# A change to a kernel

A Trainium2 kernel in Tile. Each change is traced through the code before it is run; then its result is given, and at the end why.

## The inputs

The reference program's inputs, by name, type and shape:

~~~text
x: float32 [4096, 256]
adj: float32 [4096, 4096]
L0_gnn_W: float32 [256, 256]
L0_gnn_b: float32 [256]
L0_gnn_a: float32 [8, 64]
L1_gnn_weight: float32 [256, 256]
L1_gnn_bias: float32 [256]
L2_gnn_W1: float32 [64, 256]
L2_gnn_W2: float32 [64, 64]
L2_gnn_W3: float32 [64, 256]
L2_gnn_U1: float32 [2, 256, 256]
L2_gnn_U2: float32 [2, 256, 256]
L2_gnn_ln_g: float32 [256]
L2_gnn_ln_b: float32 [256]
L3_gnn_W: float32 [512, 256]
L3_gnn_b: float32 [256]
~~~

## The kernel

This version passes the check below. Parts that the changes do not touch are left out, as marked.

~~~python
import math
from contextlib import ExitStack
import concourse.bass as bass
import concourse.tile as tile
from concourse import mybir
from concourse._compat import with_exitstack
from concourse.masks import make_identity
F32 = mybir.dt.float32
I32 = mybir.dt.int32
F32R = mybir.dt.float32r
BF16 = mybir.dt.bfloat16
FP8 = mybir.dt.float8e4
U8 = mybir.dt.uint8
# ... lines 14 to 18 left out
PSUM = bass.MemoryType.PSUM
DRAM = bass.MemoryType.DRAM
P = 128
# ... lines 22 to 36 left out
class Net:
    def __init__(self, ctx, tc, args, out):
        self.ctx, self.tc, self.nc, self.out = ctx, tc, tc.nc, out
        self.__dict__.update(args)
        self.N, self.D = self.x.shape
        self.NB = self.N // P
        assert self.D == 256 and self.N % 1024 == 0 and self.N <= 4096
        self.rows = lambda a: a.rearrange("(b p) d -> p b d", p=P)
    def constants(self):
        nc = self.nc
        pool = self.ctx.enter_context(self.tc.tile_pool(name="const", bufs=1))
        self.ident = pool.tile([P, P], F32, name="ident")
# ... lines 49 to 72 left out
    def transposed(self, psum, pool, src, name, bufs=2, out=None):
# ... lines 74 to 77 left out
        for c in range(2):
            ps = psum.tile([P, 512], F32, name="ps_tp")
# ... lines 80 to 92 left out
    def split(self, dst, src):
        self.nc.scalar.copy(dst[:, 0, :], src)
        self.nc.vector.tensor_sub(dst[:, 1, :], src, dst[:, 0, :].bitcast(F32))
    def open_x(self):
        pool = self.ctx.enter_context(self.tc.tile_pool(name="x", bufs=1, side="right"))
        self.X = pool.tile([P, self.NB, self.D], F32, name="X")
    def open_split(self):
        pool = self.ctx.enter_context(self.tc.tile_pool(name="split", bufs=1))
        self.XD = pool.tile([P, self.NB, 2, self.D], F32R, name="XD")
    def out_space(self):
        pool = self.ctx.enter_context(self.tc.tile_pool(name="xos", bufs=1, space=DRAM))
        self.xo = pool.tile([self.NB, P, 2, self.D], F32, name="xo")
        self.xd = pool.tile([self.NB, P, 2, self.D], F32, name="xd")
    def adj_space(self):
        N, NB = self.N, self.NB
        pool = self.ctx.enter_context(self.tc.tile_pool(name="adjs", bufs=1, space=DRAM))
        self.IT = min(1024, N)
        self.nad = pool.tile([N // self.IT, P, NB, self.IT], U8, name="nad")
        self.adjs = pool.tile([self.NB, P, self.NB, P], F32, name="adjs")
    def keep(self, pool, a, b, g, G=8):
        nc = self.nc
        to = self.adjs[b, :, g * G:(g + 1) * G, :]
        k = b - g * G
        if not 0 <= k < G:
            nc.sync.dma_start(to, a.bitcast(F32))
            return
        own = pool.tile([P, P], F32R, name="adj_own")
        nc.gpsimd.tensor_add(own, a[:, k, :].bitcast(F32), self.ident)
        nc.sync.dma_start(to[:, k, :], own.bitcast(F32))
        for part in (slice(0, k), slice(k + 1, G)):
            if part.start < part.stop:
                nc.sync.dma_start(to[:, part, :], a[:, part, :].bitcast(F32))
    def adj_product(self, pool, ps, b, rhs, bufs=3, G=4):
        nc = self.nc
        for g in range(self.NB // G):
            a = pool.tile([P, G, P], F32R, name="adj_piece", bufs=bufs)
            nc.sync.dma_start(a.bitcast(F32), self.adjs[bass.ds(b, 1), :, g * G:(g + 1) * G, :].rearrange("o p g i -> (o p) g i"))
            for k in range(G):
                jc = g * G + k
                nc.tensor.matmul(ps, a[:, k, :], rhs(jc).rearrange("p s d -> p (s d)"),
                                 start=(jc == 0), stop=(jc == self.NB - 1))
            yield
    def bytes_of(self, pool, b, G=8):
        nas = []
        for g in range(self.NB // G):
            na = pool.tile([P, G, self.IT], U8, name="na", bufs=2 * (self.NB // G))
# ... lines 139 to 149 stand in the diff
            edges = nas[g][:, :, at:at + P].bitcast(FP8)
            if g % 2:
                nc.scalar.mul(a, edges, 2.0 ** 5)
            else:
                nc.vector.tensor_scalar_mul(a, edges, 2.0 ** 5)
            pieces.append(a)
        return pieces
    def layer0(self):
        nc, tc, NB, D, N = self.nc, self.tc, self.NB, self.D, self.N
        H, C = 8, 32
        C1 = C + 1
        IT = min(1024, N)
        Q = IT // P
        keep = self.ctx.enter_context(tc.tile_pool(name="l0k", bufs=1, space=DRAM))
        self.fits = keep.tile([1, 1], I32, name="fits")
        with ExitStack() as ctx:
            pool = ctx.enter_context(tc.tile_pool(name="l0", bufs=1))
            dram = ctx.enter_context(tc.tile_pool(name="l0d", bufs=1, space=DRAM))
            both = pool.tile([P, NB, 2, H], F32, name="both")
            lp, lc = both[:, :, 0, :], both[:, :, 1, :]
            nlc = pool.tile([P, NB, H], F32, name="nlc")
            fac = pool.tile([P, 4, NB, H], F32, name="fac")
            lpd = dram.tile([H, N], F32, name="lpd")
            def row_logits(t, h, it):
                nc.gpsimd.dma_start(t, bass.AP(tensor=lpd.tensor, offset=lpd.offset + h * N + it * IT, ap=[[0, P], [1, IT]]))
                return t
            first = pool.tile([P, IT], F32, name="lpb0")
            nad = self.nad
# ... lines 178 to 180 left out
            self.sums0(both, nlc, fac, lpd, nad, zd, gmd, lambda: row_logits(first, 0, 0))
            self.open_x()
            self.load1()
            X, xr = self.X, self.rows(self.x)
            gp = ctx.enter_context(tc.tile_pool(name="l0gm", bufs=1))
            work = ctx.enter_context(tc.tile_pool(name="l0w", bufs=2))
            psum = ctx.enter_context(tc.tile_pool(name="l0ps", bufs=2, space=PSUM))
            K = 4
            gm = gp.tile([P, NB, H // 2, 6 * C1], BF16, name="gm")
            na = gp.tile([P, NB, IT], U8, name="na")
            later = []
            per_head = Q // 2 // (H // 2)
            for half in range(2):
                for it in range(N // IT):
                    i0 = it * Q
                    for g in range(NB // K):
                        nc.sync.dma_start(na[:, g * K:(g + 1) * K], nad[it, :, g * K:(g + 1) * K, :])
                        if it == 0:
                            nc.sync.dma_start(gm[:, g * K:(g + 1) * K], gmd[half, :, g * K:(g + 1) * K])
                    if half:
                        nc.sync.dma_start(X[:, i0:i0 + Q, :], xr[:, i0:i0 + Q, :])
# ... lines 202 to 263 left out
        with self.tc.If(self.nc.values_load(self.fits, min_val=0, max_val=1) == 0):
            self.general0()
    def factors0(self, wp, ps, both, nlc, fac):
        nc, NB = self.nc, self.NB
# ... lines 268 to 273 left out
        pt = ps.tile([P, 512], F32, name="ps_tp")
# ... lines 275 to 281 left out
        pb = ps.tile([P, 512], F32, name="ps_tp")
        nc.tensor.matmul(pb[:, :3 * H], one, diag, start=True, stop=True)
        big = wp.tile([P, 3, H], F32, name="big")
# ... lines 285 to 303 left out
    def sums0(self, both, nlc, fac, lpd, nad, zd, gmd, then):
        nc, tc, NB, D, N = self.nc, self.tc, self.NB, self.D, self.N
# ... lines 306 to 308 left out
        IT = min(1024, N)
        with ExitStack() as ctx:
            wp = ctx.enter_context(tc.tile_pool(name="l0a", bufs=1))
            work = ctx.enter_context(tc.tile_pool(name="l0aw", bufs=2))
            pre = ctx.enter_context(ExitStack())
            ps = pre.enter_context(tc.tile_pool(name="l0aps", bufs=1, space=PSUM))
# ... lines 315 to 338 left out
            for b in range(0, NB, 2):
# ... lines 340 to 360 left out
                pl = ps.tile([P, 512], F32, name="ps_tp")
# ... lines 362 to 406 left out
            G = 4
            for b in range(0, NB, 2):
                it, i = divmod(b * P, IT)
# ... lines 410 to 441 left out
    def general0(self):
        nc, tc, NB, D, X = self.nc, self.tc, self.NB, self.D, self.X
        H, C = 8, 32
        C1 = C + 1
        IT = 512
        Q = IT // P
        G = min(8, NB)
        with ExitStack() as ctx:
# ... lines 450 to 458 left out
            with ExitStack() as pre:
                wp = pre.enter_context(tc.tile_pool(name="l0pre", bufs=1))
                ps = pre.enter_context(tc.tile_pool(name="l0ps", bufs=2, space=PSUM))
# ... lines 462 to 488 left out
            ep = ctx.enter_context(tc.tile_pool(name="l0e", bufs=2))
# ... lines 490 to 493 left out
            with tc.For_i(0, NB, Q) as i0:
# ... lines 495 to 545 left out
                def attend(h, bc, e0):
                    po = ps_o.tile([C1, IT], F32, name="po")
                    for g in range(NB // 2):
                        e1 = ep.tile([P, 2, IT], F32, name="e1", bufs=3)
                        e2 = ep.tile([P, 2, IT], F32, name="e2", bufs=2)
# ... lines 551 to 576 left out
                ahead = largest(0)
                for h in range(H):
                    now, ahead = ahead, (largest(h + 1) if h + 1 < H else None)
                    attend(h, *now)
                xs = X[:, bass.ds(i0, Q), :]
# ... lines 582 to 584 left out
    def load1(self):
        self.ctx1 = ExitStack()
        pool = self.pool1 = self.ctx1.enter_context(self.tc.tile_pool(name="l1", bufs=1, side="right"))
        self.weight1, self.bias1 = self.load_w(pool, self.w1, "w1"), self.load_row(pool, self.b1, "bias1")
    def layer1(self):
        nc, tc, NB, D, X = self.nc, self.tc, self.NB, self.D, self.X
        with self.ctx1 as ctx:
            pool, w1, bias, dg = self.pool1, self.weight1, self.bias1, self.diagr
            work = ctx.enter_context(tc.tile_pool(name="l1w", bufs=2))
            psum = ctx.enter_context(tc.tile_pool(name="l1ps", bufs=2, space=PSUM))
            XD = self.XD
            for g in range(NB // 4):
                xT = self.transposed(psum, work, X[:, 4 * g:4 * g + 4, :], "xT")
                for q in range(4):
                    ps = psum.tile([P, 512], F32, name="ps_sup")
                    for c in range(2):
                        nc.tensor.matmul(ps[:, :D], xT[:, c, q * P:(q + 1) * P], w1[:, c, :],
                                         start=(c == 0), stop=(c == 1))
                    self.split(XD[:, 4 * g + q], ps[:, :D])
            pd = psum.tile([P, 512], F32, name="ps_sup")
            for jc in range(NB):
                nc.tensor.matmul(pd, dg[:, jc:jc + 1].to_broadcast([P, P]), XD[:, jc].rearrange("p s d -> p (s d)"),
                                 start=(jc == 0), stop=(jc == NB - 1))
            row = pool.tile([P, D], F32, name="row1")
            nc.vector.tensor_add(row, pd[:, :D], bias)
            nc.vector.tensor_add(row, row, pd[:, D:])
            nas = []
            ahead = self.adj_pieces(work, nas, 0)
            for b in range(NB):
                ps = psum.tile([P, 512], F32, name="ps_adj")
                now, ahead = ahead, None
                for g, a in enumerate(now):
                    self.keep(work, a, b, g)
                    for k in range(8):
                        jc = g * 8 + k
                        nc.tensor.matmul(ps, a[:, k, :], XD[:, jc].rearrange("p s d -> p (s d)"),
                                         start=(jc == 0), stop=(jc == NB - 1))
                if b + 1 < NB:
                    ahead = self.adj_pieces(work, nas, b + 1)
                xb = X[:, b:b + 1, :]
                nc.vector.tensor_add(xb[:, 0], xb[:, 0], ps[:, :D])
                nc.vector.tensor_add(xb[:, 0], xb[:, 0], ps[:, D:])
                nc.vector.tensor_add(xb[:, 0], xb[:, 0], row)
                self.layernorm(work, xb, xb)
                nc.gpsimd.dma_start(self.xd[b, :, 0, :], xb[:, 0])
    def layer2(self):
        nc, tc, NB, D, X, N = self.nc, self.tc, self.NB, self.D, self.X, self.N
# ... lines 632 to 646 stand in the diff
            w1 = pre[:A, 320:576].rearrange("p (c m) -> p c m", c=2)
            for t, w in ((aw1, self.aw1t), (aw3, self.aw3t)):
                nc.scalar.dma_start(t, w.rearrange("(c p) m -> p c m", p=P))
            nc.scalar.dma_start(aw2, self.aw2t)
            for c in range(2):
                pt = psum.tile([P, 512], F32, name="ps_tp")
                nc.tensor.transpose(pt[:A, :P], aw1[:, c, :], self.ident)
                nc.scalar.copy(w1[:, c, :], pt[:A, :P])
            for c in range(2):
                pt = psum.tile([P, 512], F32, name="ps_tp")
# ... lines 657 to 661 left out
            nc.vector.tensor_scalar_add(rdeg, self.deg, 1.0)
            nc.vector.reciprocal(rdeg, rdeg)
            start = pool.tile([P, 2], I32, name="start")
            nc.vector.memset(start[:, 0:1], LEAST_BITS)
# ... lines 666 to 672 stand in the diff
                nc.vector.memset(cs[:, i:i + 1], v)
            spread = pool.tile([P, NB], F32, name="spread")
            hvar = pool.tile([P, NB], F32, name="hvar")
            rsp = pool.tile([P, NB], F32, name="rsp")
# ... lines 677 to 679 left out
            above = pool.tile([P, NB], F32, name="above")
# ... lines 681 to 683 left out
            M = N // 256
            T = N // 512
            tin = pool.tile([P, NB, T], BF16, name="tin")
            tto = pool.tile([P, NB, T], BF16, name="tto")
            qd = dram.tile([P, 2, N], F32, name="qd")
# ... lines 689 to 692 left out
            xtd = dram.tile([NB, P, 2, D], F32, name="xtd")
            rowd = dram.tile([1, NB + 1], I32, name="rowd")
            XD = self.XD
            def at(b):
                return bass.ds(b, 1)
            def held(step, b, n):
                src = X if step else es[1].rearrange("p (b d) -> p b d", d=D)
                b = b if step else b % 16
                return src[:, b:b + n, :].rearrange("p q (c m) -> p q c m", c=2)
            def keys(step, src):
                ws, _, qs = es
# ... lines 704 to 708 left out
                sums = kept[A:A + 1, 400:528].rearrange("p (s m) -> p s m", s=2)
                qps = [t[A:, c:c + 1024].rearrange("p (s m) -> p s m", s=2) for t, c in ((kept, 1024), (ws, 3072))]
                for s in range(2):
                    nc.vector.tensor_copy(id2[:, s, :], self.ident[:A, :A])
                nc.vector.tensor_copy(mom1[:, :A], self.ident[:A, :A])
                nc.vector.memset(kr[:, :, A:A + 1], 1.0)
                for g in range(NB // 4):
                    yield
                    xT = held(step, 4 * g, 4)
                    pl = psum.tile([P, 2, 512], F32, name="ps_logit", bufs=2)
                    for c in range(2):
                        for q in range(4):
                            nc.tensor.transpose(pl[:, c, q * P:(q + 1) * P], src[:, 4 * g + q, c * P:(c + 1) * P], self.ident)
                    nc.scalar.copy(xT.rearrange("p q c m -> p c q m"), pl.rearrange("p c (q m) -> p c q m", q=4))
                    cols = slice(g * 512, (g + 1) * 512)
                    pk = psum.tile([P, 512], F32, name="ps_tp")
# ... lines 725 to 728 left out
                    nc.scalar.copy(qs[A:, cols], pk[A:, :])
                    qp = qps[g % 2]
                    nc.scalar.copy(qp[:, 0].bitcast(F32R), pk[A:, :])
                    nc.vector.tensor_sub(qp[:, 1].bitcast(F32R), qs[A:, cols], qp[:, 0])
                    pr = psum.tile([P, 512], F32, name="ps_tp")
                    for q in range(4):
                        nc.tensor.transpose(pr[:, q * A:(q + 1) * A], qs[:A, g * 512 + q * P:g * 512 + (q + 1) * P],
                                            self.ident[:A, :A])
# ... lines 737 to 740 left out
                pm = ps1.tile([P, 512], F32, name="ps_r")
                for b in range(NB):
                    nc.tensor.matmul(pm[:A + 1, :A + 1], kr[:, b, :], kr[:, b, :], start=(b == 0), stop=(b == NB - 1))
                nc.vector.tensor_scalar_mul(mom1[:, A:], pm[:A, :A + 1], 1.0 / N)
                nc.vector.tensor_copy(sums[:, 0], pm[A:A + 1, :A])
                nc.vector.tensor_scalar_mul(sums[:, 1], sums[:, 0], -1.0 / N / N)
                pc = psum.tile([P, 512], F32, name="ps_tp")
                nc.tensor.matmul(pc[:, :2 * A + 1], id2.rearrange("p s m -> p (s m)"), mom1, start=True, stop=True)
                nc.vector.tensor_copy(mom, pc[:, :2 * A + 1])
                for c in range(N // 1024):
# ... lines 751 to 753 left out
                    nc.scalar.copy(kT[:A, cols], kc)
                    nc.vector.tensor_sub(kT[A:, cols], kc, kT[:A, cols].bitcast(F32))
                pc = psum.tile([P, 512], F32, name="ps_tp")
                nc.tensor.matmul(pc[:A, :A], sums[:, 0], sums[:, 1], start=True, stop=True)
                nc.vector.tensor_add(mom1[:, A:2 * A], mom1[:, A:2 * A], pc[:A, :A])
                pc = psum.tile([P, 512], F32, name="ps_tp")
# ... lines 760 to 762 left out
            def spreads(step, mom, qs, qg):
                for g in range(NB // 4):
                    pg = psum.tile([P, 512], F32, name="ps_tp")
# ... lines 766 to 771 left out
                    nc.scalar.copy(t, pg[:, :, :A])
                    nc.vector.tensor_mul(t, t, pg[:, :, A:])
                    nc.vector.tensor_reduce(hvar[:, 4 * g:4 * g + 4], t, AX.X, ALU.add)
                nc.vector.tensor_scalar_max(hvar, hvar, 1e-6)
                nc.scalar.activation(lnr, hvar, AF.Ln)
                nc.scalar.activation(spread, lnr, AF.Exp, scale=0.5)
                nc.scalar.activation(rsp, lnr, AF.Exp, scale=-0.5)
                nc.scalar.activation(lnr, lnr, AF.Identity, scale=0.5, bias=cs[:, 0:1])
                if step == 0:
                    nc.vector.tensor_scalar(hvar, hvar, 0.5, -0.7, op0=ALU.mult, op1=ALU.add)
                    nc.vector.tensor_scalar_add(qsp, spread, QUANTILE[-1])
                else:
                    nc.vector.tensor_scalar_mul(hvar, hvar, -0.5)
                    nc.vector.tensor_mul(hvar, hvar, rsp)
                    nc.vector.tensor_scalar(qsp, spread, CENTRAL[2], CENTRAL[3], op0=ALU.mult, op1=ALU.add)
            def product(q, out, **exp):
                e2 = out.rearrange("p (c n) -> p c n", n=1024)
                for c in range(HALF // 512):
                    pl = psum.tile([P, 2, 512], F32, name="ps_logit", bufs=2)
                    for s in range(2):
                        for t in range(2):
                            nc.tensor.matmul(pl[:, s, :], q[:, t, :], kT[:, (2 * c + s) * 512:(2 * c + s + 1) * 512],
                                             start=(t == 0), stop=(t == 1))
                    to = e2[:, c]
                    if exp:
                        nc.scalar.activation(to, pl.rearrange("p s n -> p (s n)"), AF.Exp, accum_out=exp["sums"][:, c:c + 1])
                    else:
                        nc.scalar.copy(to, pl.rearrange("p s n -> p (s n)"))
                    yield
            def small(name, n=1, bufs=1):
                return work.tile([P, n], F32, name=name, bufs=bufs)
            def fma(out, x, scale, bias, func=AF.Identity):
                nc.scalar.activation(out, x, func, scale=scale, bias=bias)
                return out
            def evaluate(name, e, c, bufs=1):
                S = small(name, bufs=bufs)
                junk = work.tile([P, N], BF16, name="v", bufs=1)
                nc.vector.scalar_tensor_tensor(junk, e, c, e, op0=ALU.is_ge, op1=ALU.mult, accum_out=S)
                return S
            def queries(b):
                q = work.tile([P, 2, P], F32R, name="q", bufs=2)
                nc.sync.dma_start(q.bitcast(F32), qd[:, :, b * P:(b + 1) * P])
                return q
            def scores(b, q):
                zp = small("zp", HALF // 512, bufs=2)
                yield from product(q, es[b % 3][:, :N], sums=zp)
                zj = small("zj", HALF // 512)
                nc.scalar.activation(zj, zp, AF.Identity, accum_out=Zs[:, b:b + 1])
            def guessed(step, b):
                above = ABOVE[step]
                e = es[b % 3][:, :N]
                Z = Zs[:, b:b + 1]
                t = small("t")
                z = small("z")
                if step == 0:
                    nc.scalar.activation(t, Z, AF.Ln, scale=(1 - TOP_P) / N)
# ... lines 828 to 832 left out
                else:
                    nc.scalar.activation(t, Z, AF.Ln, scale=1 / N)
# ... lines 835 to 838 left out
                nc.scalar.activation(c1, z, AF.Exp, scale=spread[:, b:b + 1])
                nc1 = small("nc1")
                nc.scalar.mul(nc1, c1, -1.0)
                yield
# ... lines 843 to 849 left out
                def rest(k):
                    if k == 0:
                        nc.scalar.activation(z, z, AF.Square)
                        fma(ri, z, 0.5, lnr[:, b:b + 1], AF.Exp)
# ... lines 854 to 865 left out
                if b < 2:
                    for k in range(4):
                        rest(k)
                    junk = work.tile([P, N], BF16, name="v", bufs=1)
                    nc.vector.scalar_tensor_tensor(junk, e, c1, e, op0=ALU.is_ge, op1=ALU.mult, accum_out=S1)
                else:
                    fs = small("fs", 4)
                    for s in range(2):
                        for i, f in ((0, AF.Relu), (2, AF.Sign)):
                            ja = work.tile([P, HALF], U8, name="ja", bufs=1)
                            nc.scalar.activation(ja, e[:, s * HALF:(s + 1) * HALF], f, bias=nc1,
                                                 accum_out=fs[:, i + s:i + s + 1])
# ... lines 878 to 904 left out
            def nucleus(step, b, c, low, far, thr, pm=None, gw=None, sq=None):
                e = es[b % 3][:, :N]
                Z = Zs[:, b:b + 1]
# ... lines 908 to 921 left out
                for s in range(2):
                    v = work.tile([P, HALF], F32, name="v", bufs=1)
                    ec = e[:, s * HALF:(s + 1) * HALF]
                    nc.vector.scalar_tensor_tensor(v, ec, hi, ec, op0=ALU.is_lt, op1=ALU.mult,
                                                   accum_out=sb[:, s:s + 1])
# ... lines 927 to 929 left out
                    yield
                c8 = cand.rearrange("p (j k) -> p j k", k=8)
                nc.vector.tensor_reduce(hids[:, b:b + 1], c8[:, :, 7], AX.X, ALU.max)
# ... lines 933 to 940 left out
                yield
# ... lines 942 to 949 left out
                nc.vector.tensor_reduce(cut, tmp, AX.X, ALU.max)
                kept = small("kept", TOPS, 1)
                nc.vector.tensor_scalar(kept, bef[:, :TOPS], thr, None, op0=ALU.is_lt)
                nc.vector.scalar_tensor_tensor(tmp, top, cut, kept, op0=ALU.is_equal, op1=ALU.mult, accum_out=K)
                r = small("inv", bufs=3)
                nc.vector.tensor_mul(tmp, kept, bef[:, 1:])
                nc.vector.tensor_reduce(r, tmp, AX.X, ALU.max)
# ... lines 957 to 961 left out
                nc.vector.tensor_reduce(nxt, tmp, AX.X, ALU.min)
                nc.vector.tensor_tensor(nxt, nxt, hi, ALU.min)
                nc.vector.tensor_scalar(rest, cand, cut, None, op0=ALU.is_equal)
                with nc.allow_low_precision(reason="counts up to 16"):
                    nc.vector.tensor_reduce(tin[:, b, :], rest.rearrange("p (j k) -> p j k", k=16), AX.X, ALU.add)
# ... lines 967 to 971 left out
                yield
                for j in range(T):
                    ec = e[:, j * 512:(j + 1) * 512]
                    nc.vector.scalar_tensor_tensor(ec, ec, edge[:, j:j + 1], ec, op0=ALU.is_ge, op1=ALU.mult)
                return r
            def reload(src, a, b):
# ... lines 978 to 984 stand in the diff
                            e2, Z = exact_scores(b)
                            r2 = exact_nucleus(e2, Z)
                            if step == 1:
                                finish(b, whole(closing(b, attention(e2), r2, bases(b))))
                            else:
                                store(b, attention(e2), r2)
                    with tc.If(nc.values_load(row[:, NB - 1:NB], min_val=0, max_val=1) == 0):
                        if step == 1:
                            e2, Z = exact_scores(NB - 1)
                            r2 = exact_nucleus(e2, Z)
                            nc.scalar.mul(h[:, 0], attention(e2)[:, :D], r2)
                        else:
# ... lines 997 to 1003 stand in the diff
                nc.vector.tensor_scalar(tmp, Zs, 1e30, None, op0=ALU.is_lt)
                nc.vector.scalar_tensor_tensor(ok, Zs, 1e-20, tmp, op0=ALU.is_gt, op1=ALU.mult)
                nc.vector.scalar_tensor_tensor(ok, cuts, 0.0, ok, op0=ALU.is_gt, op1=ALU.mult)
# ... lines 1007 to 1012 left out
                nc.vector.tensor_sub(tin, tto, tin)
                flat = lambda t: t.rearrange("p b m -> p (b m)")
                nc.vector.tensor_scalar(flat(tto), flat(tto), 0.0, None, op0=ALU.is_gt)
# ... lines 1016 to 1021 stand in the diff
                nc.vector.tensor_reduce(each, pt[:NB, :P], AX.X, ALU.min)
                pt = psum.tile([P, 512], F32, name="ps_tp")
                nc.tensor.transpose(pt[:1, :NB], each, self.ident[:NB, :NB])
                row = work.tile([1, NB + 1], I32, name="row", bufs=1)
                nc.vector.tensor_copy(row[:, :NB], pt[:1, :NB])
                nc.vector.tensor_reduce(row[:, NB:], pt[:1, :NB], AX.X, ALU.min)
                nc.sync.dma_start(rowd, row)
                return rowd
            def exact_scores(b, e=None):
                q = work.tile([P, 2, P], F32R, name="q", bufs=2)
                nc.sync.dma_start(q.bitcast(F32), qd[:, :, bass.ds(b * P, P)])
                if e is None:
                    e = es[(NB - 2) % 3][:, :N]
                whole(product(q, e))
                nb = work.tile([P, 1], F32, name="nb", bufs=1)
                nc.vector.tensor_reduce(nb, e, AX.X, ALU.max)
                nc.vector.tensor_scalar(nb, nb, -1.0, LOG_LIFT, op0=ALU.mult, op1=ALU.add)
                Z = work.tile([P, 1], F32, name="Z", bufs=1)
                nc.scalar.activation(e, e, AF.Exp, bias=nb, accum_out=Z)
                return e, Z
            def exact_nucleus(e, Z):
                CH = 1024
                thr = work.tile([P, 1], F32, name="thr", bufs=1)
                nc.vector.tensor_scalar_mul(thr, Z, TOP_P)
                junk = work.tile([P, N], BF16, name="v", bufs=1)
                t, cand = start[:, 0:1], start[:, 1:2]
                for bit in range(FREE_BITS - 1, -1, -1):
                    S = work.tile([P, 1], F32, name="S", bufs=1)
                    nc.vector.scalar_tensor_tensor(junk, e, cand.bitcast(F32), e, op0=ALU.is_ge, op1=ALU.mult,
                                                   accum_out=S)
# ... lines 1052 to 1060 left out
                S = work.tile([P, 1], F32, name="S", bufs=1)
                nc.vector.scalar_tensor_tensor(junk, e, tf, e, op0=ALU.is_gt, op1=ALU.mult, accum_out=S)
# ... lines 1063 to 1067 left out
                sums = work.tile([P, N // CH], F32, name="sums", bufs=1)
                before = -1.0
                for c in range(N // CH):
# ... lines 1071 to 1080 left out
                    nc.vector.scalar_tensor_tensor(ec, eq, lim[:, 1:2], ec, op0=ALU.mult, op1=ALU.add,
                                                   accum_out=sums[:, c:c + 1])
                r = work.tile([P, 1], F32, name="r", bufs=1)
                nc.vector.tensor_reduce(r, sums, AX.X, ALU.add)
# ... lines 1085 to 1087 left out
            def turn(e, g):
                pt = psum.tile([P, 512], F32, name="ps_tp")
                for k in range(4):
                    jc = 4 * g + k
                    nc.tensor.transpose(pt[:, k * P:(k + 1) * P], e[:, jc * P:(jc + 1) * P], self.ident)
# ... lines 1093 to 1101 left out
                pa = ps1.tile([P, 512], F32, name="ps_a")
# ... lines 1103 to 1106 left out
                pr = ps1.tile([P, 512], F32, name="ps_r")
# ... lines 1108 to 1147 left out
            def result(steps):
                try:
                    next(steps)
                except StopIteration as end:
                    return end.value
            def whole(steps):
                while True:
                    try:
                        next(steps)
                    except StopIteration as end:
                        return end.value
# ... lines 1159 to 1169 left out
            def bank():
                return psum.tile([P, 512], F32, name="ps_tp")
            def project(step, b):
                two = slice(b, b + 2)
                rows = lambda t: t.rearrange("b p d -> p b d")
                pl = psum.tile([P, 2, 512], F32, name="ps_logit", bufs=2)
# ... lines 1176 to 1186 left out
                for q in range(2):
                    for c in range(2):
                        nc.tensor.matmul(pl[:, q, :], xT[:, q, c, :], wt[:, c].rearrange("p k m -> p (k m)"),
                                         start=(c == 0), stop=(c == 1))
                xb = work.tile([P, 2, D], F32, name="xb", bufs=2)
                if step == 0:
                    nc.scalar.copy(XD[:, two, 0, :], pl[:, :, :D])
                    nc.scalar.copy(xb, pl[:, :, D:])
                    nc.vector.tensor_sub(XD[:, two, 1, :], pl[:, :, :D], XD[:, two, 0, :].bitcast(F32))
                    nc.scalar.dma_start(rows(pd[two]), xb)
                    xs = work.tile([P, 2, D], F32, name="part", bufs=1)
                    nc.gpsimd.tensor_add(xs, X[:, two, :], affine.unsqueeze(1).to_broadcast([P, 2, D]))
                    nc.gpsimd.dma_start(rows(xd[two, :, 1, :]), xs)
                else:
                    nc.sync.dma_start(xb, rows(xd[two, :, 0, :]))
                    nc.scalar.copy(X[:, two, :], pl[:, :, :D])
                    xs = work.tile([P, 2, D], F32, name="part", bufs=1)
                    nc.scalar.copy(xs, pl[:, :, D:])
# ... lines 1205 to 1210 left out
            def closing(b, pa, r, xb, hand=None, queue=nc.scalar):
# ... lines 1212 to 1214 left out
                if hand:
                    hand(h)
                    yield
                nc.gpsimd.tensor_add(hb, hb, xb[:, 0])
                yield
# ... lines 1220 to 1222 left out
                yield
                self.layernorm(work, h, h, nc.gpsimd)
                yield
                queue.dma_start(xo[at(b), :, 0].rearrange("o p d -> (o p) d"), hb)
                return h
            def ahead3(b, h, pz, last=False, queue=nc.scalar):
                part = XD[:, b] if last else work.tile([P, 2, D], F32, name="part", bufs=1).bitcast(F32R)
                nc.scalar.copy(part[:, 0], pz[:, D:])
                nc.scalar.copy(h[:, 0], pz[:, :D])
                nc.vector.tensor_sub(part[:, 1], pz[:, D:], part[:, 0].bitcast(F32))
                yield
                if not last:
                    queue.dma_start(xtd[at(b)].rearrange("o p s d -> (o p) s d"), part.bitcast(F32))
                queue.dma_start(xo[at(b), :, 1].rearrange("o p d -> (o p) d"), h[:, 0])
            def finish(b, h, last=False):
                whole(ahead3(b, h, weighted(turned(h[:, 0], bank()), bank()), last))
            def weights(step):
                ut = (self.u1t, self.u2t)[step]
# ... lines 1241 to 1246 stand in the diff
                if step == 0:
                    found = keys(0, X)
                found = whole(found)
                whole(scores(0, queries(0)))
# ... lines 1251 to 1253 left out
                for b in range(0, NB, 2):
                    if b == 16:
                        whole(scores(1, queries(1)))
                        guess = drained(guessed(step, 1))
                    if edge:
                        v = result(edge)
# ... lines 1260 to 1268 left out
                pr = whole(diffusion(step, 0))
                whole(diffused(step, 0, pr, xb))
                whole(keep(step, 0, xb))
                pr = whole(diffusion(step, 1))
                aTs = [turn(es[0], g) for g in range(2)]
                q, xb = queries(2), base(step, 1)
                xc, pa, done, guessing = None, None, {}, iter(())
                pieces = (0, 0, 2, 1, 2, 1, 2, 0) if step == 0 else (0, 0, 2, 1, 1, 2, 1, 1)
                with tc.manual_schedule(engines={ET.PE, ET.Activation, ET.DVE, ET.Pool}):
                    for b in range(NB - 1):
                        ahead = b + 2 < NB
                        edge = nucleus(step, b + 1, *guess)
                        if ahead:
# ... lines 1282 to 1287 stand in the diff
                                    if step == 0:
                                        store(b - 1, pa, rs.pop(b - 1))
                                    else:
                                        close = closing(b - 1, pa, rs.pop(b - 1), xc, queue=nc.gpsimd)
                                        next(close)
                                difs = diffused(step, b + 1, pr, xb)
                                next(difs)
                                kept = keep(step, b + 1, xb)
                                pa = ps1.tile([P, 512], F32, name="ps_a")
                                if not ahead:
                                    whole(guessing)
                                    guessing = iter(())
                            if s < 2 and ahead:
                                next(score)
                                if s == 0:
                                    whole(guessing)
                                    guessing = guessed(step, b + 2)
                                next(score)
                                if s == 1:
                                    next(score, None)
                            if step == 1 and b - 2 in done:
                                if s == 2:
                                    pl = psum.tile([P, 2, 512], F32, name="ps_logit", bufs=2)
# ... lines 1311 to 1317 stand in the diff
                            if s == 3 and step == 1 and b - 2 in done:
                                put = ahead3(b - 2, done.pop(b - 2), pz, queue=nc.gpsimd)
                                next(put)
                            if s in (1, 3, 7) and close:
                                v = result(close)
                                if s == 7:
                                    done[b - 1] = v
                            if s in (2, 4, 6):
                                result(kept)
                            if s == 6 and put:
                                whole(put)
                            if s == 2 and ahead and b + 3 < NB:
                                q = queries(b + 3)
                            if s == 6:
                                if ahead:
# ... lines 1333 to 1335 left out
                            if s >= 2 and ahead:
                                guess = next(guessing)
                            if s < 6:
                                v = result(edge)
                                if v is not None:
                                    rs[b + 1] = v
                            if s == 0:
# ... lines 1343 to 1352 stand in the diff
                                reload((xfd, xtd)[step], 0, NB - 4)
                b = NB - 1
                r = rs.pop(b)
                flag = nc.values_load(row[:, NB:], min_val=0, max_val=1)
                if step == 0:
                    store(b - 1, pa, rs.pop(b - 1))
                    mend(step, row, flag, es[b % 3][:, :N], r)
                else:
                    close = closing(b - 1, pa, rs.pop(b - 1), xc)
                    next(close)
                    finish(b - 2, done.pop(b - 2))
                pa = ps1.tile([P, 512], F32, name="ps_a")
                aTs = [turn(es[b % 3], 0)]
                if step == 0:
                    found = keys(1, X)
                    next(found)
                for g in range(8):
                    if g < 7:
                        aTs.append(turn(es[b % 3], g + 1))
                    gather(pa, aTs.pop(0), g)
                    if step == 0:
                        to = min(4 * g + 4, NB - 1)
                        nc.sync.dma_start(X[:, 4 * g:to, :], xad[4 * g:to].rearrange("b p d -> p b d"))
                        if g > 1:
                            next(found)
                    elif g == 4:
                        finish(b - 1, whole(close))
                if step == 0:
                    nc.scalar.mul(X[:, b, :], pa[:, :D], r)
                    reload(xfd, NB - 4, NB)
                else:
# ... lines 1384 to 1417 stand in the diff
                nc.scalar.mul(low, ps[:, D:], rdeg[:, b:b + 1])
                nc.vector.tensor_add(x[:, 1], x[:, 1], bias)
                h = work.tile([P, 1, D], F32, name="h")
                nc.vector.tensor_add(x[:, 1], x[:, 1], low)
                nc.vector.scalar_tensor_tensor(h[:, 0], ps[:, :D], rdeg[:, b:b + 1], x[:, 1], op0=ALU.mult, op1=ALU.add)
                nc.vector.scalar_tensor_tensor(h[:, 0], h[:, 0], 0.0, x[:, 0], op0=ALU.max, op1=ALU.add)
# ... lines 1424 to 1440 stand in the diff
    net.constants()
    net.adj_space()
    net.out_space()
# ... lines 1444 to 1449 left out
def kernel(**inputs):
    import numpy as np
    import concourse.bacc as bacc
    from concourse.bass_utils import run_bass_kernel_spmd
# ... lines 1454 to 1485 left out
~~~

## The check

Each version is built for the chip and then run in the instruction-level simulator with its race detector on. The run must end, and the outputs must be finite and agree with the reference within bounds. A version can fail by a data race, a semaphore race, a deadlock, NaN or inf, wrong values, a read of memory that it has not written, or a refusal by the build. The simulator fills memory that was never written with NaN and refuses most reads of bytes that still belong to an earlier tile. Tile gives a tile its slot at its first write; tiles of one tag take their slots in the order in which the code first writes them, while other ready work may be reordered; a deadlock over slots is found when the kernel is built. The race detector takes semaphore waits and drains, with what follows from them, as order. Queue order serves between TensorE's matmuls and transposes, except in the row-tile case below; on another engine it does not order a compute instruction's write after an earlier compute instruction's read, whatever the distance. It also counts as data races, when nothing orders them, two engines on one PSUM bank and 32-partition quadrant, reads included; two matmuls from different row tiles of one tiling mode into one bank and quadrant; and two Pool instructions in which different Q7 cores both read or both write the same 16 partitions, the cores being counted from each operand's start partition. A wait on an engine's compute instruction covers its earlier compute instructions. Most reads of SBUF or PSUM bytes last written under another tensor's name are refused, padding included.

## Change 1, to the kernel above

~~~diff
--- before.py
+++ after.py
@@ -139,11 +139,11 @@
             self.nc.scalar.dma_start(na, self.nad[b * P // self.IT, :, g * G:(g + 1) * G, :])
             nas.append(na)
         return nas
-    def adj_pieces(self, pool, nas, b, G=8):
+    def adj_pieces(self, pool, nas, b, G=8, load=None):
         nc = self.nc
         at = b * P % self.IT
         if at == 0:
-            nas[:] = self.bytes_of(pool, b)
+            nas[:] = (load or self.bytes_of)(pool, b)
         pieces = []
         for g in range(self.NB // G):
             a = pool.tile([P, G, P], F32R, name="adj_piece", bufs=2 * (self.NB // G))
@@ -632,15 +632,18 @@
         A = 64
         HALF = N // 2
         with ExitStack() as ctx:
-            pool = ctx.enter_context(tc.tile_pool(name="l2", bufs=1))
-            work = ctx.enter_context(tc.tile_pool(name="l2w", bufs=2))
-            psum = ctx.enter_context(tc.tile_pool(name="l2ps", bufs=2, space=PSUM))
-            ps1 = ctx.enter_context(tc.tile_pool(name="l2ps1", bufs=1, space=PSUM))
+            big = ExitStack()
+            rows2 = big.enter_context(tc.tile_pool(name="l2", bufs=1))
+            pool = ctx.enter_context(tc.tile_pool(name="l2s", bufs=1, side="right"))
+            work = ctx.enter_context(tc.tile_pool(name="l2w", bufs=2, side="right"))
+            self.ctx3 = ExitStack()
+            psum = self.psum2 = self.ctx3.enter_context(tc.tile_pool(name="l2ps", bufs=2, space=PSUM))
+            ps1 = self.ps2 = self.ctx3.enter_context(tc.tile_pool(name="l2ps1", bufs=1, space=PSUM))
             dram = ctx.enter_context(tc.tile_pool(name="l2d", bufs=1, space=DRAM))
             xo = self.xo
             wt = pool.tile([P, 2, 2, D], F32, name="wt")
             wkq = pool.tile([P, 2, 2, A], F32, name="wkq")
-            es = [pool.tile([P, 4096], F32, name=f"e{i}") for i in range(3)]
+            es = [rows2.tile([P, 4096], F32, name=f"e{i}") for i in range(3)]
             pre = es[0]
             aw1, aw3 = (pre[:, i * 128:(i + 1) * 128].rearrange("p (c m) -> p c m", c=2) for i in range(2))
             aw2 = pre[:A, 256:256 + A]
@@ -666,7 +669,7 @@
             nc.vector.memset(start[:, 1:2], LEAST_BITS | 1 << (FREE_BITS - 1))
             ones = pool.tile([P, 1], F32, name="ones")
             nc.vector.memset(ones, 1.0)
-            kT = pool.tile([P, N], F32R, name="kT")
+            kT = rows2.tile([P, N], F32R, name="kT")
             consts = [math.log(math.sqrt(2 * math.pi) / N), *QUANTILE, -FEW, 0.5 * N, 14.0, 0.75, 0.5, 400.0, CENTRAL[1], -400.0]
             cs = pool.tile([P, len(consts)], F32, name="cs")
             for i, v in enumerate(consts):
@@ -978,7 +981,7 @@
                 for k in range(a, b, 4):
                     to = min(k + 4, b)
                     nc.sync.dma_start(XD[:, k:to].bitcast(F32), src[k:to].rearrange("b p s d -> p b s d"))
-            def mend(step, row, flag, e, r, h=None):
+            def mend(step, row, flag, e, r, h=None, pairs=None):
                 with tc.If(flag == 0):
                     with tc.For_i(0, NB - 1, 1) as b:
                         with tc.If(nc.values_load(row[:, at(b)], min_val=0, max_val=1) == 0):
@@ -997,7 +1000,8 @@
                             e2, Z = exact_scores(NB - 1, e)
                             nc.vector.tensor_copy(r, exact_nucleus(e2, Z))
                     if step == 1:
-                        reload(xtd, 0, NB - 1)
+                        reload(xtd, 0, NB - 4)
+                        whole(both(pairs))
             def settled():
                 ok = work.tile([P, NB], F32, name="okay", bufs=1)
                 tmp = work.tile([P, NB], F32, name="okt", bufs=1)
@@ -1016,6 +1020,7 @@
                 nc.vector.scalar_tensor_tensor(flat(tto), flat(tin), 0.0, flat(tto), op0=ALU.is_lt, op1=ALU.mult)
                 nc.vector.tensor_reduce(tmp, tto, AX.X, ALU.max)
                 nc.vector.scalar_tensor_tensor(ok, tmp, 0.0, ok, op0=ALU.is_equal, op1=ALU.mult)
+                yield
                 pt = psum.tile([P, 512], F32, name="ps_tp")
                 nc.tensor.transpose(pt[:NB, :P], ok, self.ident)
                 each = work.tile([NB, 1], F32, name="each", bufs=1)
@@ -1241,6 +1246,23 @@
                 for i in range(2):
                     nc.scalar.dma_start(wt[:, :, i], ut[1 - i].rearrange("(c p) m -> p c m", p=P))
                 nc.scalar.dma_start(affine, row_broadcast((self.ln_b, self.ln_g)[step], D))
+            def early(ps, b, groups):
+                for g in groups:
+                    a = work.tile([P, 4, P], F32R, name="adj_piece", bufs=3)
+                    nc.sync.dma_start(a.bitcast(F32), self.adjs[b, :, 4 * g:4 * g + 4, :])
+                    k = b - 4 * g
+                    if 0 <= k < 4:
+                        nc.gpsimd.tensor_sub(a[:, k, :], a[:, k, :].bitcast(F32), self.ident)
+                    for k in range(4):
+                        jc = 4 * g + k
+                        if jc == NB - 1:
+                            yield a
+                        nc.tensor.matmul(ps, a[:, k, :], XD[:, jc].rearrange("p s d -> p (s d)"),
+                                         start=(jc == 0), stop=(jc == NB - 1))
+                    yield
+            def both(pairs):
+                for b in range(2):
+                    yield from early(pairs[:, b], b, range(7))
             weights(0)
             for step in range(2):
                 nc.scalar.preload_act_table_set("natural_log_exp_and_others")
@@ -1282,6 +1304,10 @@
                             score = scores(b + 2, q)
                             beside = diffusion(step, b + 2)
                         close, kept, put = None, None, None
+                        if step == 1 and not ahead:
+                            pairs = psum.tile([P, 2, 512], F32, name="ps_logit", bufs=2)
+                            beside = both(pairs)
+                            pieces = (0, 2, 2, 2, 2, 2, 2, 2)
                         for s in range(8):
                             if s == 0:
                                 if b:
@@ -1311,7 +1337,7 @@
                                     xT = turned(done[b - 2][:, 0], pl[:, 0])
                                 elif s == 3:
                                     pz = weighted(xT, pl[:, 1])
-                            if ahead:
+                            if ahead or step == 1:
                                 for _ in range(pieces[s]):
                                     next(beside)
                             gather(pa, aTs.pop(0), s)
@@ -1343,10 +1369,13 @@
                                 whole(difs)
                             if s == 4 and not ahead:
                                 row = settled()
+                                next(row)
                             if s < 6:
                                 aTs.append(turn(es[b % 3], s + 2))
                             elif ahead:
                                 aTs.append(turn(es[(b + 1) % 3], s - 6))
+                        if not ahead:
+                            row = result(row)
                         if ahead:
                             pr = result(beside)
                             if b + 3 == NB:
@@ -1384,34 +1413,62 @@
                     hand = []
                     close = closing(b, pa, r, bases(b), hand.append)
                     next(close)
-                    mend(step, row, flag, None, None, *hand)
+                    mend(step, row, flag, None, None, *hand, pairs)
+                    big.close()
+                    self.begin3()
+                    third = ps1.tile([P, 512], F32, name="ps_r")
+                    beside = early(third, 2, range(8))
+                    for g in range(7):
+                        next(beside)
                     reload(xtd, NB - 4, NB - 1)
+                    rests = [early(pairs[:, k], k, (7,)) for k in range(2)] + [beside]
+                    for t in rests:
+                        next(t)
                     finish(b, whole(close), True)
+                    for t in rests:
+                        next(t)
+                    self.early3 = pairs[:, 0], pairs[:, 1], third
+    def begin3(self):
+        nc, NB = self.nc, self.NB
+        work = self.work3 = self.ctx3.enter_context(self.tc.tile_pool(name="l3w", bufs=2))
+        def load(pool, b, G=8):
+            it = b * P // self.IT
+            nas = []
+            for g in range(NB // G):
+                if it % 2:
+                    na = pool.tile([P, G, self.IT], U8, name="na", bufs=NB // G)
+                else:
+                    na = self.X[:, g * G:(g + 1) * G, :].rearrange("p b d -> p (b d)").bitcast(U8)
+                    na = na.rearrange("p (k i) -> p k i", k=G)
+                nc.scalar.dma_start(na, self.nad[it, :, g * G:(g + 1) * G, :])
+                nas.append(na)
+            return nas
+        nas = load(work, 0)
+        self.pieces3 = lambda b: self.adj_pieces(work, nas, b, load=load)
+        self.ahead3 = {b: self.pieces3(b) for b in (3, 4)}
     def layer3(self):
         nc, tc, NB, D = self.nc, self.tc, self.NB, self.D
         G = 8
-        with ExitStack() as ctx:
-            pool = ctx.enter_context(tc.tile_pool(name="l3", bufs=1))
-            work = ctx.enter_context(tc.tile_pool(name="l3w", bufs=2))
-            psum = ctx.enter_context(tc.tile_pool(name="l3ps", bufs=4, space=PSUM))
+        with self.ctx3 as ctx:
+            pool = ctx.enter_context(tc.tile_pool(name="l3", bufs=1, side="right"))
+            work = ctx.enter_context(tc.tile_pool(name="l3s", bufs=2, side="right"))
             bias = self.load_row(pool, self.b3, "bias3")
             rdeg = pool.tile([P, NB], F32, name="rdeg3")
             nc.vector.tensor_scalar_max(rdeg, self.deg, 1.0)
             nc.vector.reciprocal(rdeg, rdeg)
             out = self.rows(self.out)
-            nas = []
-            def product(ps, a, jc):
-                nc.tensor.matmul(ps, a[jc // G][:, jc % G, :], self.XD[:, jc].rearrange("p s d -> p (s d)"),
-                                 start=(jc == 0), stop=(jc == NB - 1))
+            psum, ps1, pieces = self.psum2, self.ps2, self.ahead3
             def products(b):
-                ps = psum.tile([P, 512], F32, name="ps_adj")
+                if b % 4 < 2:
+                    ps = psum.tile([P, 512], F32, name="ps_tp")
+                else:
+                    ps = ps1.tile([P, 512], F32, name=("ps_r", "ps_a")[b % 2])
                 a = pieces.pop(b)
-                for jc in range(NB - 1):
-                    product(ps, a, jc)
-                return b, ps, a
-            def close(b, ps, a, done=False):
-                if not done:
-                    product(ps, a, NB - 1)
+                for jc in range(NB):
+                    nc.tensor.matmul(ps, a[jc // G][:, jc % G, :], self.XD[:, jc].rearrange("p s d -> p (s d)"),
+                                     start=(jc == 0), stop=(jc == NB - 1))
+                return ps
+            def close(b, ps):
                 x = work.tile([P, 2, D], F32, name="x", bufs=3)
                 nc.scalar.dma_start(x, self.xo[b])
                 low = work.tile([P, D], F32, name="low")
@@ -1424,17 +1481,13 @@
                 y = work.tile([P, 1, D], F32, name="y")
                 self.layernorm(work, y, h)
                 nc.scalar.dma_start(out[:, b, :], y[:, 0])
-            pieces = {b: self.adj_pieces(work, nas, b) for b in range(2)}
-            first = [products(b) for b in range(2)]
-            for t in first:
-                close(*t)
-                pieces[t[0] + 2] = self.adj_pieces(work, nas, t[0] + 2)
-            for b in range(2, NB):
-                t = products(b)
-                product(t[1], t[2], NB - 1)
+            for b, ps in enumerate(self.early3):
+                close(b, ps)
+            for b in range(3, NB):
+                ps = products(b)
                 if b + 2 < NB:
-                    pieces[b + 2] = self.adj_pieces(work, nas, b + 2)
-                close(*t, done=True)
+                    pieces[b + 2] = self.pieces3(b + 2)
+                close(b, ps)
 @with_exitstack
 def tile_adj_resnorm(ctx: ExitStack, tc: tile.TileContext, args, out: bass.AP):
     net = Net(ctx, tc, args, out)
~~~

### Trace

1. The diff, hunk by hunk.
 - `adj_pieces` gains `load=None`, used in place of `bytes_of` when `at == 0`.
 - Layer 2 pools: `l2` keeps the three `es` rows and `kT` in a stack `big` (left). The other tiles go to `l2s` and `l2w` on the right, and PSUM pools `l2ps` and `l2ps1` go into `self.ctx3`.
 - `mend` takes `pairs`, reloads `XD[:, 0:28]` and recomputes `both(pairs)`.
 - `settled` becomes a generator with one yield.
 - `early` and `both` are new: tag `adj_piece` in `work`, products of `self.adjs` with `XD`.
 - At b = 30 of step 1, `pairs` takes a `ps_logit` slot and 14 pieces are spread over s.
 - The tail closes `big`, runs `begin3`, opens `third` in `ps_r` and finishes three row blocks.
 - `begin3` is new (pool `l3w`, bytes in `X` or tag `na`). `layer3` uses the inherited PSUM pools.

2. PSUM banks. `ps_logit` is [P, 2, 512] F32, 4 KiB, two banks, times 2 slots = 4. `ps_tp` has 2, `ps_a` 1, `ps_r` 1: 8 in all, unchanged. No `l3ps` pool is opened any more, so layer 3 adds none.

3. SBUF. The rows in `big` are 3 × 16384 + 16384 (`kT`, N = 4096) = 65536 bytes. `l3w` holds `adj_piece` [P, 8, 128] F32R, 4096 bytes × 8 = 32768, and `na` [P, 8, 1024] U8, 8192 × 4 = 32768. That is again 65536 bytes, placed after `big.close()`. Splitting `l2` moves tiles to the other side without adding any: `early` uses the shape [P, 4, P] and `bufs=3` that `adj_product` gives the same tag. Layer 3's `l3` and `l3s` come after `l2s` and `l2w` are closed. The space closes.

4. Stack order of pools. Left: split, then `l2`, closed while on top; then `l3w`. Right: x, `l2s`, `l2w`, popped at the end of layer 2; then `l3`, `l3s`. `ctx3` exits as `l3s`, `l3`, `l3w`, `l2ps1`, `l2ps`, each on top of its side or space. `open_x` and `load1` already open right-side pools inside a context whose left pools close first, so the sides are independent.

5. Trip count of `both`. `early(…, range(7))` yields once per group, and group 6 ends at jc = 27, so the early `yield a` at jc = 31 is not met. Two blocks give 14 yields. `pieces = (0, 2, 2, 2, 2, 2, 2, 2)` sums to 14, so no `StopIteration`. `pr = result(beside)` stays under `if ahead`, so the generator is not advanced again.

6. Is `XD[:, 0:28]` the layer-3 data when b = 30 reads it? `reload((xfd, xtd)[step], 0, NB - 4)` runs at the end of b = 29. Block 27 is put by `ahead3(b - 2, …)` at s = 3 of b = 29 and its DMA is issued by `whole(put)` at s = 6, before the reload. Diffusion's last use of `XD`, for block 31, ends in b = 29. At b = 30 `ahead3(28)` writes a `part` tile and `xtd`, not `XD`. Closed. At step 0, `if ahead or step == 1` leaves the new branch alone.

7. Could `ps_logit` deadlock in the manual schedule? `pairs` is first written at s = 1; `pl` of s = 2 takes the other slot. The previous `pl` (b = 29) is drained by `next(put)` at s = 3 of b = 29. b = 30 makes no scores. Inside `mend`, `product` then has one slot while `pairs` holds the other; each `pl` is copied out before the next needs it, so it is slower but it advances.

8. Pool and PE order at s = 1. `nc.gpsimd.tensor_sub(a[:, k, :], …)` waits only for its own sync DMA, and that DMA waits for a slot freed by earlier matmuls. The reload waits for the gpsimd DMA issued at b = 29. No arrow points back to a later instruction.

9. Is the operand right? `keep` stores a + ident in the block where k = b - g·G, and layer 3 wants a without it. `early` subtracts ident where `k = b - 4 * g` is in 0..3: b = 0, 1, 2 all in g = 0. With entries like 0, 1, 2 the subtraction is exact. GpSimd works from SBUF to SBUF here; out and in are the same AP, and `keep` shows an F32R output from GpSimd. The loop that reuses `k` comes after.

10. The mended path. If flag is 0, rows are rewritten in `xtd`, `reload(xtd, 0, NB - 4)` refreshes blocks 0..27 and `both(pairs)` restarts at jc = 0 with `start=True`, so on a chip the stale sums are overwritten. Blocks 28..30 are reloaded afterwards in both paths. The call `mend(step, row, flag, None, None, *hand, pairs)` has one element in `hand` (`hand(h)` before the first yield), so `h` and `pairs` land in their places. `both` is defined before any call.

11. Tail. `third` advances 7 groups. Then three `early` generators each do jc = 28, 29, 30 and stop at `yield a`, holding three `adj_piece` slots out of three. `finish(31)` draws only `ps_tp` banks and named work tiles; no further `adj_piece` is asked for until the last matmuls. `ahead3(…, last)` writes `XD[:, 31]`, and then the second `next` issues jc = 31 with stop. No other `start` touches those banks. The Trainium skill's PSUM page states that `first_mm` clears the whole bank for the written quadrants; `pairs[:, 0]`, `pairs[:, 1]` and `third` are in three banks, so the partial sums survive.

12. `settled` split. `row = settled(); next(row)` at s = 4 issues the checks; `result(row)` after s = 7 resumes and returns `rowd` through `StopIteration`. `okay` has its own tag and is not rewritten between. `values_load(row[:, NB:])` comes later still.

13. Closing `big` early: does anything read `es` or `kT` later? After `mend` come `begin3`, `early`, `reload`, `closing`'s rest and `finish`. The printed lines of these do not name `es` or `kT`; the bodies of `turned` and `weighted` are left out.

14. `X` as byte storage. [8, 256] F32 is 8192 bytes, equal to 8 × 1024. Its last readers are the gathers of b = 31 and `mend`, all coded before `begin3`; Tile orders the DMA after them. The name stays `X`, so the rule on names holds. The size-changing `.bitcast(U8)` has its last dimension contiguous. Its support by the builder is not shown in a printed line, a small residue.

15. Alternation: `it` = 0 and 2 use `X`, 1 and 3 use `na` (4 slots). `nas[:] = …` mutates the list the lambda closes over. At b = 6, `pieces3(8)` loads it = 1 into tiles. At b = 14, `pieces3(16)` overwrites `X`, after the readers of it = 0, tracked as write after read. `ahead3` holds pieces 3 and 4, 8 tiles in 8 slots, and each `pieces.pop` precedes the next request.

16. Layer 3 banks: b = 3 `ps_a`, 4 and 5 `ps_tp`, 6 `ps_r`, 7 `ps_a`. `third` is closed before b = 6. In `close`, ScalarE reads `ps[:, D:]` for `low`, and VectorE's read of `ps[:, :D]` follows `tensor_add(x[:, 1], x[:, 1], low)`, which waits for it, so no collision in one bank.

17. Weighing. No fault was found. The riskiest new access is the byte DMA into `X`, closed by its place after `mend` and by the matching 8192 bytes. Next comes the set of three held `adj_piece` slots, which is exactly enough. The residue is the left-out helpers and the bitcast. The forecast is a pass.

Verdict before the run: it passes the check (chance of passing: 77 in 100).

### Result

The version deadlocked.

~~~text
DeadlockException: Deadlock detected!
Tile ps_logit_45163 (needed by I-45134, BassTileLoopBlock from kernel.py::986) is waiting for a slot of tag 'ps_logit' (without tag= or offset=, a tile's tag is its name) of pool 'l2ps' (bufs=2); only 1 of that tag's slots is held (by ps_logit_44654), but this control-flow block can't start until as many are free as its body uses.
Tile adj_piece_46005 (needed by I-46006, InstDMACopy from kernel.py::1252) is waiting for a slot of tag 'adj_piece' (without tag= or offset=, a tile's tag is its name) of pool 'l2w' (bufs=3); all of that tag's slots are held by adj_piece_45986, adj_piece_45993, adj_piece_45999.
If the tiles on a line above must be live at the same time, raise bufs= for their tag or give some of them another tag.
  line 1535, in kernel: with tile.TileContext(nc) as tc:
~~~

## Trying a fix

The first line names the loop in `mend`, line 986. Its body reaches `exact_scores`, where `product` asks for four `ps_logit` tiles in turn, so the block wants both slots. `ps_logit_44654` is `pairs`, which the change opens at b = 30 and keeps until the last matmuls after `mend`; one slot is free. Step 7 held that one would advance, but the loop cannot start. The second line, at 1252 in `early`, follows: the three held pieces are likely groups 0 to 2 of `both(pairs)` in `mend`, whose matmuls need the `XD` reload behind the loop; `adj_piece_46005` is the fourth. The mended path must need no second pair of banks, and all eight are taken. As `both(pairs)` rebuilds `pairs` there from jc = 0, the patch gives `product` that tile as scratch, in the loop and for block NB - 1.

~~~diff
--- before.py
+++ after.py
@@ -788,8 +788,8 @@
                     nc.vector.tensor_mul(hvar, hvar, rsp)
                     nc.vector.tensor_scalar(qsp, spread, CENTRAL[2], CENTRAL[3], op0=ALU.mult, op1=ALU.add)
-            def product(q, out, **exp):
+            def product(q, out, into=None, **exp):
                 e2 = out.rearrange("p (c n) -> p c n", n=1024)
                 for c in range(HALF // 512):
-                    pl = psum.tile([P, 2, 512], F32, name="ps_logit", bufs=2)
+                    pl = psum.tile([P, 2, 512], F32, name="ps_logit", bufs=2) if into is None else into
                     for s in range(2):
                         for t in range(2):
@@ -986,5 +986,5 @@
                     with tc.For_i(0, NB - 1, 1) as b:
                         with tc.If(nc.values_load(row[:, at(b)], min_val=0, max_val=1) == 0):
-                            e2, Z = exact_scores(b)
+                            e2, Z = exact_scores(b, into=pairs)
                             r2 = exact_nucleus(e2, Z)
                             if step == 1:
@@ -994,5 +994,5 @@
                     with tc.If(nc.values_load(row[:, NB - 1:NB], min_val=0, max_val=1) == 0):
                         if step == 1:
-                            e2, Z = exact_scores(NB - 1)
+                            e2, Z = exact_scores(NB - 1, into=pairs)
                             r2 = exact_nucleus(e2, Z)
                             nc.scalar.mul(h[:, 0], attention(e2)[:, :D], r2)
@@ -1033,10 +1033,10 @@
                 nc.sync.dma_start(rowd, row)
                 return rowd
-            def exact_scores(b, e=None):
+            def exact_scores(b, e=None, into=None):
                 q = work.tile([P, 2, P], F32R, name="q", bufs=2)
                 nc.sync.dma_start(q.bitcast(F32), qd[:, :, bass.ds(b * P, P)])
                 if e is None:
                     e = es[(NB - 2) % 3][:, :N]
-                whole(product(q, e))
+                whole(product(q, e, into))
                 nb = work.tile([P, 1], F32, name="nb", bufs=1)
                 nc.vector.tensor_reduce(nb, e, AX.X, ALU.max)
~~~

At step 1 the printed lines in `mend` no longer ask for a `ps_logit` slot, so the loop can start while `pairs` lives, and the `adj_piece` slots turn over once `XD` is reloaded. Step 0 passes None and is unchanged. The four products share one tile, each waiting for the copy before it; `both(pairs)` then restarts with `start=True`. No bank or byte is added. The remaining risk is a later fault in layer 3 or its byte view of `X`, which the build had not reached. Chance of passing: 75 in 100.

The patched version passed the check.

The pass confirms that the loop's demand for a second `ps_logit` slot closed the cycle; it does not settle whose groups held `adj_piece`, nor show that the mended branch ran, and the patched version was not run on a chip. The patch cures the fault for the check. It gives up the two-slot overlap of matmuls and copies in that branch. "Until the last matmuls after `mend`" is false: `close(b, ps)` in layer 3 still reads `pairs`.

## Why change 1 failed

The rule comes from the message: a control-flow block whose body uses no tile that already holds a slot of a tag cannot start until as many slots of that tag are free as its body uses; the loop's body does not use `pairs`, and `pairs` has its last readers after the block, so neither can go first. Before change 1 no `ps_logit` tile in the printed lines stayed live across `mend`, so both slots were free when the loop was reached.

On a chip. The build stops while the instructions are being ordered, so no program exists and nothing reaches a chip.

The trace in hindsight. Step 7 went wrong. It met the exact place and closed it with "`product` then has one slot while `pairs` holds the other; each `pl` is copied out before the next needs it, so it is slower but it advances". That assumed slots are handed out one by one inside a `tc.For_i` body, while the body's demand has to be met at entry. The printed code showed the demand: `bufs=2`, four trips of `product`, and `pairs` live from before `mend` to `self.early3`.

Step 8 looked for a backward arrow only around s = 1, not across the `mend` block. Step 17's "No fault was found" fell with step 7.

To carry over. When a change keeps a tile live across a `tc.If` or `tc.For_i` whose body does not use that tile, count the slots of its tag that the block's body uses, callees included, and require that many free at entry besides the one held. Giving a slot back inside the body before the next tile is asked for does not lower that need.
